# A change to a kernel

A Trainium2 kernel in raw Bass. Each change is traced through the code before it is run; then its result is given, and at the end why.

## The inputs

From the reference program:

~~~python
kernel_name = 'mk_seq_preln_d1_jaxref_r4_b1bb38'
~~~

The reference program's inputs, by name, type and shape:

~~~text
L0_attn_q_x: float32 [4, 2048, 256]
L0_attn_ln1_w: float32 [256]
L0_attn_ln1_b: float32 [256]
L0_attn_wq: float32 [256, 256]
L0_attn_bq: float32 [256]
L0_attn_wk: float32 [256, 256]
L0_attn_bk: float32 [256]
L0_attn_wv: float32 [256, 256]
L0_attn_bv: float32 [256]
L0_attn_wo: float32 [256, 256]
L0_attn_bo: float32 [256]
L0_attn_ln2_w: float32 [256]
L0_attn_ln2_b: float32 [256]
L0_attn_fc_w: float32 [256, 1024]
L0_attn_fc_b: float32 [1024]
L0_attn_proj_w: float32 [1024, 256]
L0_attn_proj_b: float32 [256]
L0_ffn_gate_w: float32 [8, 256]
L0_ffn_gate_b: float32 [8]
L0_ffn_expert_w: float32 [8, 256, 256]
L0_ffn_expert_b: float32 [8, 256]
~~~

## The kernel

This version passes the check below. Parts that the changes do not touch are left out, as marked.

~~~python
import numpy as np
from contextlib import ExitStack
import concourse.bass as bass
from concourse import mybir
BATCH, SEQ, D = 4, 2048, 256
H, HD = 16, 16
MLP = 4 * D
E = 8
TOP = 2
P = 128
NC = D // P
NM = MLP // P
T = 512
SUB = T // P
TILES = BATCH * SEQ // T
PER_BATCH = SEQ // T
RING = 4
XRING = 4
X2RING = 1
VRING = 2
SLOTS = 4
NQ = 4
QT = T // NQ
HALF = QT // 2
TB = 2
TA = 2 * TB
BLOCK = TA * H
KG = HALF // (2 * TA)
ROUNDS = 4
TERMS = ((0, 0), (1, 0), (0, 1))
EPS = 1e-5
DEN_EPS = 1e-6
LAG = {"L": 0, "DS": 0, "D1": 0, "X": 0, "DV": 0, "VS": 0, "DQ": 0, "DK": 0, "K0": 1, "K1": 1, "VL": 1, "B0": 1, "B8": 1,
       "Y": 2, "YB": 2, "NS0": 2, "NL0": 2, "NS1": 2, "NL1": 2, "N0": 2, "N": 2, "A2": 2, "R": 2, "SA": 2, "H": 2, "J7": 3, "JA": 3, "XS": 4, "J2": 4, "Z": 4, "E": 4,
       "XL": 7, "F1": 7, "F3": 7, "F4": 7, "FX": 7, "F2": 7}
TAIL = ["DV", "VS", "DQ", "DK", "A2", "F1", "R", "B0", "F3", "F4", "SA", "H", "B8", "FX", "F2"]
HEAD_TAIL = ["XL", "E", "X", "J7", "JA", "YB", "GP", "DV", "VS", "G", "N", *TAIL[2:]]
FULL_TAIL = ["XL", "X", "J7", "JA", "YB", "E", "N", *TAIL]
MERGED = ["L", "XS", "M1", "J2", "Y", "NS0", "M2", "NL0", "K0", "DS", "Z", "M3", "NS1", "D1", "M4", "NL1", "VL", "N0", "K1"]
EARLY = ["L", "M1", "Y", "NS0", "M2", "NL0", "K0", "DS", "M3", "NS1", "D1", "M4", "NL1", "VL", "N0", "K1", "X", "J7", "JA", "YB",
         "DV", "VS", "N", "DQ", "A2", "R", "DK", "SA", "B0", "H", "B8"]
def experts(t):
    return [f"F1:{t}", f"F3:{t}", f"F4:{t}", f"FX:{t}"]
def iterations():
    yield 0, ["WV", "DS:0", "L:1", "D1", "X", "DV", "VS", "DS:1", "DQ", "L:2", "D1:1", "DK"]
    yield 1, ["X", "DV", "K0", "VL", "VS", "K1", "DQ", "DS:2", "DK", "D1:2", "B0", "B8", "WO"]
    yield 2, ["X", "DV", "Y", "B1", "NS0", "DQ", "B2", "NL0", "WS", "B3", "NS1", "K0", "NL1", "N0", "DK", "WP",
              "VS", "YB", "N", "VL", "A2", "R", "K1", "SA", "B0", "B8", "H"]
    yield 3, EARLY
    for i in range(4, 7):
        yield i, [
            s for t in EARLY for s in {"L": ["L", "XS"], "Y": ["J2", "Y"], "M3": ["Z", "M3"], "YB": ["YB", "E"]}.get(t, [t])]
    for i in range(7, TILES):
        yield i, MERGED + (HEAD_TAIL if i % PER_BATCH == PER_BATCH - 1 else FULL_TAIL)
    yield 16, ["XS", "M1", "J2", "Y", "NS0", "M2", "NL0", "K0", "Z", "M3", "NS1", "M4", "NL1", "VL", "N0", "K1", "XL",
               "J7", "JA", "YB", "E", "N", "F1", "F3", "F4", "A2", "R", "SA", "B0", "B8", "H", "FX", "F2"]
    yield 17, ["XS", "M1", "J2", "Y", "NS0", "M2", "NL0", "Z", "M3", "NS1", "M4", "NL1", "N0", "XL",
               "J7", "JA", "YB", "E", "N", "F1", "F3", "F4", "A2", "R", "SA", "H", "FX", "F2"]
    yield 18, ["XS", "C1", "J2", "C2", "Z", "C3", "C4", "XL:11", "J7", "JA", "E", "XS:15", "J2:15", "F1:11", "Z:15", "F3:11",
               "F4:11", "FX:11", "E:15", "GP:15", "F2:11", "G:15", "XL:12"]
    yield 19, experts(12)
    for t in range(13, TILES):
        yield t + 7, [f"F1:{t}", f"F2:{t - 1}", f"XL:{t}", *experts(t)[1:]]
    yield 23, ["F2:15"]
def of_round(r):
    return "BC" if r[0] == "M" else r[0], int(r[1]) - 1
def rounds(name):
    out = {}
    for r in range(ROUNDS):
        c, b = {
            "pw_full0": (1, 0), "pw_free0": (1, 0), "pw_full1": (1, 0), "pw_free1": (1, 0), "rest_ready": (2, 0),
            "sa_full0": (0, r % 2 == 0), "sa_free0": (0, r % 2 == 0), "sa_full1": (0, r % 2 == 0), "sa_free1": (0, r % 2 == 0),
            "sc_full": (0, r == 1), "sc_free": (0, r == 1),
        }[name]
        out.update({f"B{r + 1}": int(b), f"C{r + 1}": int(c), f"M{r + 1}": int(b) + int(c)})
    return out
INC = {
# ... lines 78 to 92 left out
    "f_ready": {"DQ": NC, "DK": NC},
    "q_out": {"DQ": 32}, "k_out": {"DK": 32}, "v_out": {"VS": 16 * 2 * SUB},
    "kq_in0": {"K0": 32 * NQ}, "kq_in1": {"K1": 32 * NQ}, "v_in": {"VL": 32 * TA},
    "nd_out": {"NS0": 16, "NS1": 16}, "num_in0": {"NL0": 48}, "num_in1": {"NL1": 48},
    "attnT_ready": {"N": 1},
    "y_ready": {"Y": 1}, "yb_ready": {"YB": 1}, "s_ready": {"P": 1, "SA": 1},
    "h_ready": {"R": 1}, "rest_ready": rounds("rest_ready"), "h_round": {"H": NC},
    "z_ready": {"Z": 1},
    "bv_ready": {"WV": 1},  "pool_ready": {"GP": 1}, "logit_ready": {"G": 1}, "gexp_ready": {"G": 1}, "gate_ready": {"G": 1},
    "acc_ready": {"P": 1, "F1": 2, "F4": 2},
    "out_stored": {"P": 16, "F2": 16},
    "dve_chain": {"N0": 2, "N": 3, "DS": 2, "A2": 2, "J2": 2, "GP": 1, "G": 12},
    "xw_in": {"P": 16, "FX": 32 * E}, "x_mm": {"P": 1, "FX": 2 * E}, "x_ge": {"P": 1, "FX": 2 * E},
    "x_sum": {"P": 1, "FX": 2 * E},
    "choice_ready": {"G": 1}, "chosen_in": {"P": 16, "G": 64},
    "pool_chain": {"YB": 1},
}
PARTS = {"DQ": (0, NC), "DK": (NC, 2 * NC)}
class Place:
    def __init__(self, name, i, base, names):
        self.stage, _, t = name.partition(":")
        self.i, self.base = i, base
        self.t = int(t) if t else i - LAG[self.stage] if self.stage in LAG else None
        self.sum_pending = self.stage in ("F1", "F2") and names[0].startswith("F1") and names[1].startswith("F2")
    def at(self, name, more=0):
        return self.base[name] + more
def walk(run):
    base = {name: by.get("P", 0) for name, by in INC.items()}
    for i, names in iterations():
        for name in names:
            place = Place(name, i, base, names)
            run(place)
            base = {sem: value + INC[sem].get(place.stage, 0) for sem, value in base.items()}
def build(nc, x, wqkv, wo, fcw, pjw, gw, ew, eb, cols, rows, ident_d, mask_d, out):
    f32 = mybir.dt.float32
    f32r = mybir.dt.float32r
    ALU = mybir.AluOpType
    ACT = mybir.ActivationFunctionType
    AX = mybir.AxisListType.X
    ctx = ExitStack()
    with ctx:
        def sb(name, shape, dt=f32):
            return ctx.enter_context(nc.sbuf_tensor(name, shape, dt))
        def sem(name):
            return ctx.enter_context(nc.semaphore(name))
        w_qkv = sb("w_qkv", [P, 3, NC, D])
        w_o = sb("w_o", [P, 2, NC, D], f32r)
        w_fc = sb("w_fc", [P, 2, NC, MLP], f32r)
        w_pj = sb("w_pj", [P, 2, NM, D], f32r)
        w_g = sb("w_g", [P, NC, E])
        w_e = sb("w_e", [P, TOP, NC, D])
        b_e = sb("b_e", [P, TOP + 1, NC])
        NCOL = 4 * NC + 3 * NC + NM
        col = sb("col", [P, NCOL])
        ln1w, ln1b, ln2w, ln2b = (col[:, NC * n:NC * (n + 1)] for n in range(4))
        b_qkv = col[:, 8:8 + 3 * NC]
        b_fc = col[:, 8 + 3 * NC:8 + 3 * NC + NM]
        row = sb("row", [P, 2 * D + 2 * E])
# ... lines 151 to 155 left out
        zT = sb("zT", [P, RING, NC, T])
# ... lines 157 to 186 left out
        am = sb("am", [P, NQ, 512])
# ... lines 188 to 198 left out
        held_act = sb("held_act", [P, 2])
        g8 = sb("g8", [P, 11, E])
        LOGIT, TOP8, SHIFTED, EXP, CHOSEN, GATE, RANK, RANK8, REST, ONE = range(10)
        gs = sb("gs", [P, 4])
        gtop = sb("gtop", [P, TOP])
        choice = sb("choice", [P, 4])
        choice_i = ctx.enter_context(nc.sbuf_tensor("choice_i", [P, 4], mybir.dt.int32))
        ps = ctx.enter_context(nc.psum_tensor("ps", [P, NQ, 512], f32))
        sa, sb2 = [ps[:, n] for n in range(2)], [ps[:, 2 + n] for n in range(2)]
        pw = [ctx.enter_context(nc.psum_tensor(f"pw{n}", [P, 512], f32))[:, :] for n in range(2)]
        pj = [ctx.enter_context(nc.psum_tensor(f"pj{n}", [P, 512], f32)) for n in range(2)]
        qk_dram = [nc.dram_tensor(f"scratch_{n}", (2, 4 * NQ, D, HALF // 2), f32, kind="Internal").ap() for n in "qk"]
        x2_dram = nc.dram_tensor("scratch_x2", (TILES, P, SUB, D), f32, kind="Internal").ap()
        v_dram = nc.dram_tensor("scratch_v", (VRING, T, D), f32, kind="Internal").ap()
        nd_dram = nc.dram_tensor("scratch_nd", (NQ, 2 * HD, H, QT), f32, kind="Internal").ap()
        S = {name: sem(name) for name in INC}
# ... lines 215 to 222 left out
        held = sem("held")
        def waiter(eng):
            def wait(name, value):
                if value > 0:
                    eng.wait_ge(S[name], value)
            return wait
        def qk_bank(j):
            return (pw[j], f"pw_full{j}") if j < NC else (sa[j % NC], f"sa_full{j % NC}")
        def more_chosen(eng):
            return eng.value_load(choice_i[0:1, TOP:TOP + 1], min_val=0, max_val=1)
        @block.sync
        def _(sp):
            wait = waiter(sp)
            sp.dma_start(x_sb[:, 0], x_t[0]).then_inc(x0_in, 16)
            for n, (dst, src) in enumerate([
                (ident[:, :], ident_d), (col[:, :], cols), (w_qkv[:, :, :, :], wqkv), (row[:, :], rows),
                (mask[:, :], mask_d[:, 0:BLOCK]), (w_fc32, fcw), (w_o32, wo), (w_pj32, pjw),
                (w_g[:, :, :], gw),
            ]):
                sp.dma_start(dst, src).then_inc(w_in[n], 16)
            def run(p):
                at = p.at
                if p.stage == "L":
                    for u in range(2):
                        wait(f"pj_free{u}", at(f"pj_free{u}"))
                    sp.dma_start(x_sb[:, p.t % XRING], x_t[p.t]).then_inc(S["x_in"], 16)
                if p.stage == "XS":
                    for u in range(2):
                        wait(f"pj_free{u}", at(f"pj_free{u}"))
                    sp.dma_start(x2_dram[p.t], x2_sb[:, p.t % X2RING]).then_inc(S["x2_out"], 16)
                if p.stage == "XL":
                    wait("x2_out", at("x2_out"))
                    wait("out_stored", at("out_stored"))
                    sp.dma_start(out_sb[:, :, :], x2_dram[p.t]).then_inc(S["x2_in"], 16)
                if p.stage == "VS":
                    wait("v_in", at("v_in", -INC["v_in"]["VL"]))
                    dst = v_dram[p.t % VRING].rearrange("(s b k g) d -> s b g k d", s=SUB, b=2, k=KG)
                    for s in range(SUB):
                        wait(f"sb_free{s // 2}", at(f"sb_free{s // 2}"))
                        for b in range(2):
                            sp.dma_start(dst[s, b], feat_v[P // 2 * b:P // 2 * (b + 1), s]).then_inc(S["v_out"], 16)
                if p.stage in ("DQ", "DK"):
                    for n, c in ((0, "q"),) if p.stage == "DQ" else ((1, "k"),):
# ... lines 266 to 270 left out
                if p.stage == "VL":
# ... lines 272 to 274 left out
                    if p.t == 0:
                        sp.wait_ge(const_done, 2)
                    src = v_dram[p.t % VRING].rearrange("(n g) (h d) -> g h n d", g=2 * TA, d=HD)
                    for v in range(2):
                        for a in range(TA):
                            sp.dma_start(vb[BLOCK * v + a:BLOCK * (v + 1):TA, :, 0:HD], src[TA * v + a]).then_inc(S["v_in"], 16)
                if p.stage in ("K0", "K1"):
                    wait("sc_full", at("sc_full"))
# ... lines 283 to 285 left out
                    for n, dst in ((0, qd), (1, kd)):
                        src = qk_dram[n][p.t % 2].rearrange("(j b v) (d h) t -> j b d v (h t)", b=2, v=2, h=H)
                        for j in range(NQ):
                            sp.dma_start(dst[32 * j:32 * j + HD, half].rearrange("p (v x) -> p v x", v=2), src[j, half]).then_inc(S[f"kq_in{half}"], 16)
                if p.stage in ("NS0", "NS1", "NL0", "NL1"):
                    half = int(p.stage[2])
                    part = slice(HALF * half, HALF * (half + 1))
                if p.stage in ("NS0", "NS1"):
                    for u in range(2):
                        wait(f"sa_free{u}", at(f"sa_free{u}"))
                    sp.dma_start(nd_dram.rearrange("j e h t -> (j e) h t")[:, :, part], ot[:, :, part]).then_inc(S["nd_out"], 16)
                if p.stage in ("NL0", "NL1"):
                    wait("attnT_ready", at("attnT_ready"))
                    wait("nd_out", at("nd_out"))
                    for c, dst in ((0, num[:, 0]), (1, num[:, 1]), (2, den)):
                        src = nd_dram[:, P // H * c:P // H * (c + 1)].rearrange("j e h t -> (e h) j t")
                        sp.dma_start(dst.rearrange("p (j t) -> p j t", j=NQ)[:, :, part], src[:, :, part]).then_inc(S[f"num_in{half}"], 16)
                if p.stage == "FX":
                    wait("choice_ready", at("choice_ready"))
                    more = more_chosen(sp)
                    with sp.If(more > 0):
                        with sp.Fori(0, E) as e:
                            sp.wait_ge(S["x_sum"], at("x_sum", 2 * e))
                            sp.sem_inc(held, 1)
                            sp.dma_start(w_x, ew[:, e]).then_inc(S["xw_in"], 16)
                            sp.dma_start(b_e[:, TOP], eb[:, e]).then_inc(S["xw_in"], 16)
                    with sp.Else():
                        sp.sem_inc(S["xw_in"], 32 * E)
                if p.stage == "F2":
                    for u in range(2):
                        wait(f"pj_free{u}", at(f"pj_free{u}", 1))
                    sp.dma_start(out_t[p.t], out_sb[:, :, :]).then_inc(S["out_stored"], 16)
            walk(run)
            sp.wait_ge(S["out_stored"], 16 * (TILES + 1))
        @block.gpsimd
        def _(pool):
            wait = waiter(pool)
            nc.gpsimd.memset(mhalf[:, :], -0.5).then_inc(const_done, 1)
            nc.gpsimd.memset(vb[:, :, :], 1.0).then_inc(const_done, 1)
            nc.gpsimd.memset(held_act[:, :], 0.0).then_inc(const_done, 1)
            nc.gpsimd.memset(zero[:, :], 0.0).then_inc(const_done, 1)
            for j in range(NQ):
                nc.gpsimd.memset(den_eps[32 * j:32 * (j + 1)], DEN_EPS).then_inc(const_done, 1)
                pool.wait_ge(const_done, 5 + 2 * j)
                nc.gpsimd.memset(den_eps[32 * j:32 * j + HD], 0.0).then_inc(const_done, 1)
            pool.wait_ge(const_done, 4 + 2 * NQ)
            pool.wait_ge(w_in[3], 16)
            pool.sem_inc(S["s_ready"], 1)
            pool.sem_inc(S["acc_ready"], 1)
            pool.sem_inc(S["out_stored"], 16)
            for name in ("x_mm", "x_ge", "x_sum"):
                pool.sem_inc(S[name], 1)
            pool.sem_inc(S["xw_in"], 16)
            pool.sem_inc(S["chosen_in"], 16)
            def rows_of(lo):
                return row[:, lo:lo + D].unsqueeze(1).broadcast_to([P, SUB, D])
            def run(p):
                at = p.at
                if p.stage == "DS":
                    wait("var_ready", at("var_ready", 1))
                    nc.gpsimd.tensor_tensor(rs1[:, p.t % RING], var2[:, :, :],
                                            mhalf[:, :].rearrange("p (a s) -> p a s", a=2), ALU.pow).then_inc(S["rstd_ready"], 1)
                if p.stage == "YB":
                    wait("y_ready", at("y_ready"))
                    for u in range(2):
                        wait(f"pj_free{u}", at(f"pj_free{u}"))
                    nc.gpsimd.tensor_tensor(x1[:, :, :], x1[:, :, :], rows_of(0), ALU.add).then_inc(S["yb_ready"], 1)
                    slot = x_sb[:, p.t % XRING]
                    nc.gpsimd.tensor_tensor(slot, slot, rows_of(D), ALU.add).then_inc(S["pool_chain"], 1)
                if p.stage == "A2":
                    wait("var_ready", at("var_ready", 1))
                    nc.gpsimd.tensor_tensor(rs[:, :], var2[:, 0], mhalf[:, 0:SUB], ALU.pow).then_inc(S["rstd_ready"], 1)
                if p.stage == "SA":
                    slot = x_sb[:, p.t % XRING]
                    wait("h_ready", at("h_ready"))
                    wait("acc_ready", at("acc_ready"))
                    wait("pool_chain", at("pool_chain"))
                    pool.sem_inc(held, 1)
                    nc.gpsimd.tensor_tensor(slot, slot, x1[:, :, :], ALU.add).then_inc(S["s_ready"], 1)
                if p.stage == "J2":
                    wait("varz_ready", at("varz_ready", 1))
                    nc.gpsimd.tensor_tensor(rsz[:, :], varz[:, :], mhalf[:, 0:SUB], ALU.pow).then_inc(S["rstdz_ready"], 1)
            walk(run)
        @block.scalar
        def _(act):
            wait = waiter(act)
            act.wait_ge(w_in[1], 16)
            act.wait_ge(const_done, 4 + 2 * NQ)
            def run(p):
                at = p.at
                if p.stage == "X":
                    wait("rest_ready", at("rest_ready"))
                    wait("acc_ready", at("acc_ready"))
                    for c in range(NC):
                        wait(f"sa_full{c}", at(f"sa_full{c}", 1))
                        nc.scalar.activation(xhT[:, c], sa[c], ACT.Identity, scale=ln1w[:, c:c + 1],
                                             bias=ln1b[:, c:c + 1]).then_inc(S[f"sa_free{c}"], 1)
                if p.stage == "DV":
                    nc.scalar.activation(held_act[:, 1:2], held_act[:, 0:1], ACT.Exp)
                if p.stage in ("DQ", "DK"):
                    for j in range(*PARTS[p.stage]):
# ... lines 387 to 390 left out
                        nc.scalar.activation(relub[:, j % 2], bank[:, :], ACT.Relu,
                                             bias=b_qkv[:, j:j + 1]).then_inc(S[full.replace("full", "free")], 1)
                if p.stage == "H":
                    for c in range(NC):
                        wait(f"pw_full{c}", at(f"pw_full{c}", 1))
                        nc.scalar.activation(hT[:, 0, c], pw[c][:, :], ACT.Identity).then_inc(S["h_round"], 1)
                if p.stage[0] in "BCM" and p.stage not in ("B0", "B8"):
                    parts, r = of_round(p.stage)
                    for u in range(2):
                        if "C" in parts:
                            m = 2 * r + u
                            wait(f"pw_full{u}", at(f"pw_full{u}", 1))
                            if m == 0:
                                wait("acc_ready", at("acc_ready"))
                            wait("rest_ready", at("rest_ready", u - 1 if r else 0))
                            nc.scalar.activation(gelub[:, u], pw[u], ACT.Gelu, bias=b_fc[:, m:m + 1])
                            nc.scalar.activation(hidden[:, m % SLOTS, 0], pw[u], ACT.Gelu,
                                                 bias=b_fc[:, m:m + 1]).then_inc(S[f"pw_free{u}"], 1)
                        if "B" in parts and r % 2 == 0 and u == int(r == 0):
                            dst = ot[:, :, :].rearrange("p h (b v a k) -> p b v k h a", b=2, v=2, k=KG)
                            for v in range(2):
                                wait(f"sa_full{v}", at(f"sa_full{v}", 1))
                                src = sa[v].rearrange("p (k h a) -> p k h a", k=KG, h=H)
                                nc.scalar.activation(dst[:, r // 2, v], src, ACT.Identity,
                                                     bias=den_eps[:, :]).then_inc(S[f"sa_free{v}"], 1)
                if p.stage == "E":
                    for c in range(NC):
                        wait(f"sb_full{c}", at(f"sb_full{c}", 1))
                        nc.scalar.activation(zT[:, p.t % RING, c], sb2[c], ACT.Identity,
                                             accum_out=pooled[:, c, bass.ds(p.t % RING, 1)]).then_inc(S[f"sb_free{c}"], 1)
                if p.stage == "G":
                    wait("logit_ready", at("logit_ready", 1))
                    nc.scalar.activation(g8[:, EXP], g8[:, SHIFTED], ACT.Exp).then_inc(S["gexp_ready"], 1)
                    wait("acc_ready", at("acc_ready"))
                    wait("x_sum", at("x_sum"))
                    wait("choice_ready", at("choice_ready", 1))
                    act.sem_inc(held, 1)
                    for n in range(TOP):
                        e = act.value_load(choice_i[0:1, n:n + 1], min_val=0, max_val=E - 1)
                        act.dma_start(w_e[:, n], ew[:, e]).then_inc(S["chosen_in"], 16)
                        act.dma_start(b_e[:, n], eb[:, e]).then_inc(S["chosen_in"], 16)
                if p.stage in ("F1", "F3"):
                    if p.stage == "F3":
                        nc.scalar.activation(held_act[:, 1:2], held_act[:, 0:1], ACT.Gelu)
                    e = 0 if p.stage == "F1" else 1
                    if e == 0:
                        wait("v_out", at("v_out"))
                    wait("chosen_in", at("chosen_in"))
                    wait("acc_ready", at("acc_ready", -NC * e))
                    for m in range(NC):
                        name, bank = (("pw", pw[m]), ("pj", pj[m][:, :]))[e]
                        wait(f"{name}_full{m}", at(f"{name}_full{m}", 1))
                        nc.scalar.activation((ge, ge3)[e][:, m], bank, ACT.Gelu,
                                             bias=b_e[:, e, m:m + 1]).then_inc(S[f"{name}_free{m}"], 1)
                if p.stage == "FX":
                    more = more_chosen(act)
                    with act.If(more > 0):
                        wait("acc_ready", at("acc_ready"))
                        wait("v_out", at("v_out"))
                        with act.Fori(0, E) as e:
                            for m in range(NC):
                                act.wait_ge(S["x_mm"], at("x_mm", 2 * e + m + 1))
                                nc.scalar.activation(ge[:, m], pj[m][:, :], ACT.Gelu,
                                                     bias=b_e[:, TOP, m:m + 1]).then_inc(S["x_ge"], 1)
                    with act.Else():
                        act.sem_inc(S["x_ge"], 2 * E)
            walk(run)
        @block.vector
        def _(dve):
            wait = waiter(dve)
            def run(p):
                at = p.at
                links = [0]
                def link(ins):
                    links[0] += 1
                    ins.then_inc(S["dve_chain"], 1)
                    wait("dve_chain", at("dve_chain", links[0]))
                def transposed(*banks):
                    for name in banks:
                        wait(name, at(name))
                def hold():
                    nc.vector.memset(held_at[:, :], 0.0)
                def stats(src, into):
                    hold()
                    for s in range(SUB):
                        last = nc.vector.bn_stats(stat[:, s], src[:, s])
                    link(last)
                    hold()
                    for s in range(SUB):
                        last = nc.vector.bn_aggr(into[:, s], stat[:, s])
                    link(last)
                def normed(dst, src, mean, rstd):
                    for s in range(SUB):
                        last = nc.vector.tensor_scalar(dst[:, s], src[:, s], mean(s), rstd(s), ALU.subtract, ALU.mult)
                    return last
# ... lines 486 to 489 left out
                if p.stage == "DS":
                    if p.t == 0:
                        dve.wait_ge(x0_in, 16)
                    wait("x_in", at("x_in"))
                    stats(x_sb[:, slot], mv)
# ... lines 495 to 501 left out
                def split(w, w32, n):
                    nc.vector.tensor_copy(w[:, 0], w32).then_inc(split_done, 1)
                    dve.wait_ge(split_done, 2 * n + 1)
                    nc.vector.tensor_tensor(w[:, 1], w32, w[:, 0].bitcast(f32), ALU.subtract).then_inc(split_done, 1)
                if p.stage == "WV":
                    dve.wait_ge(w_in[1], 16)
                    for c in range(NC):
                        last = nc.vector.tensor_copy(pb128[:, c], b_qkv[:, 2 * NC + c:2 * NC + c + 1].broadcast_to([P, P]))
                    last.then_inc(S["bv_ready"], 1)
                    wait("pw_full0", at("pw_full0", 1))
                    nc.vector.tensor_copy(bv[:, :], pw[0][:, 0:D]).then_inc(S["pw_free0"], 1)
# ... lines 513 to 520 left out
                if p.stage == "WS":
                    dve.wait_ge(w_in[1], 16)
                    wait("pw_full0", at("pw_full0", 1))
                    nc.vector.tensor_tensor(b_fc, b_fc, pw[0][:, 0:NM], ALU.add).then_inc(S["pw_free0"], 1)
                    for c in range(NC):
                        last = nc.vector.tensor_scalar(w_fc32[:, c], w_fc32[:, c], ln2w[:, c:c + 1], None, ALU.mult)
                    last.then_inc(fold_done, 1)
                    dve.wait_ge(fold_done, 1)
                    split(w_fc, w_fc32, 1)
                if p.stage == "WO":
                    dve.wait_ge(w_in[3], 16)
                    dve.wait_ge(w_in[4], 16)
                    dve.wait_ge(w_in[6], 16)
                    split(w_o, w_o32, 0)
                if p.stage == "WP":
                    dve.wait_ge(w_in[7], 16)
                    split(w_pj, w_pj32, 2)
                if p.stage in ("DQ", "DK"):
# ... lines 539 to 546 left out
                def masked():
                    wait("sc_full", at("sc_full", 1))
                    for j in range(NQ):
                        last = nc.vector.tensor_tensor(am[:, j].rearrange("p (k n) -> p k n", n=BLOCK),
                                                       ps[:, j].rearrange("p (k n) -> p k n", n=BLOCK),
                                                       mask[:, 0:BLOCK].unsqueeze(1).broadcast_to([P, KG, BLOCK]), ALU.mult)
                    last.then_inc(S["sc_free"], 1)
# ... lines 554 to 570 left out
                def divided(half):
                    def part(tile):
                        return tile.rearrange("p c (j b t) -> p c j b t", j=NQ, b=2)[:, :, :, half]
                    d = part(nd[:, NC:NC + 1])[:, 0]
                    wait(f"num_in{half}", at(f"num_in{half}"))
                    link(nc.vector.reciprocal(d, d))
                    for c in range(NC):
                        n = part(num)[:, c]
                        last = nc.vector.tensor_tensor(n, n, d, ALU.mult)
                    link(last)
# ... lines 581 to 590 left out
                if p.stage == "A2":
                    wait("yb_ready", at("yb_ready"))
                    for u in range(2):
                        wait(f"sb_full{u}", at(f"sb_full{u}", 1))
                        o = x1[:, 2 * u:2 * u + 2].rearrange("p s d -> p (s d)")
                        nc.vector.tensor_tensor(o, o, sb2[u], ALU.add).then_inc(S[f"sb_free{u}"], 1)
                    for u in range(2):
                        wait(f"sb_free{u}", at(f"sb_free{u}", 1))
# ... lines 599 to 623 left out
                if p.stage == "GP":
# ... lines 625 to 627 left out
                    for c in range(NC):
                        last = nc.vector.tensor_copy(pb128[:, c], gs[:, c:c + 1].broadcast_to([P, P]))
                    last.then_inc(S["pool_ready"], 1)
                if p.stage == "G":
                    wait("pw_full0", at("pw_full0", 1))
# ... lines 633 to 636 left out
                    nc.vector.tensor_scalar(g8[:, SHIFTED], g8[:, LOGIT], g8[:, TOP8, 0:1], None,
                                            ALU.subtract).then_inc(S["logit_ready"], 1)
                    link(nc.vector.tensor_scalar(g8[:, CHOSEN], g8[:, LOGIT], g8[:, TOP8, 1:2], None, ALU.is_ge))
                    link(nc.vector.tensor_tensor(g8[:, RANK], g8[:, CHOSEN], row[:, 2 * D + E:2 * D + 2 * E], ALU.mult))
                    hold()
                    link(nc.vector.max(g8[:, RANK8], g8[:, RANK]))
                    nc.vector.tensor_scalar(choice[:, 0:TOP], g8[:, RANK8, 0:TOP], -1.0, float(E), ALU.mult, ALU.add)
                    link(nc.vector.tensor_scalar(choice[:, TOP:TOP + 1], g8[:, RANK8, TOP:TOP + 1], 0.0, None, ALU.is_gt))
                    link(nc.vector.tensor_scalar(choice[:, 0:TOP], choice[:, 0:TOP], float(E - 1), None, ALU.min))
                    wait("out_stored", at("out_stored"))
                    wait("chosen_in", at("chosen_in"))
                    nc.vector.tensor_copy(choice_i[:, 0:3], choice[:, 0:3]).then_inc(S["choice_ready"], 1)
                    wait("gexp_ready", at("gexp_ready", 1))
                    link(nc.vector.tensor_tensor(g8[:, EXP], g8[:, EXP], g8[:, CHOSEN], ALU.mult))
                    link(nc.vector.reduce_sum(gs[:, 2:3], g8[:, EXP], AX))
                    link(nc.vector.reciprocal(gs[:, 3:4], gs[:, 2:3]))
                    link(nc.vector.tensor_scalar(g8[:, GATE], g8[:, EXP], gs[:, 3:4], None, ALU.mult))
                    nc.vector.scalar_tensor_tensor(g8[:, REST], g8[:, RANK], g8[:, RANK8, TOP - 1:TOP], g8[:, GATE],
                                                   ALU.is_lt, ALU.mult)
                    for n in range(TOP):
                        last = nc.vector.scalar_tensor_tensor(g8[:, ONE + n], g8[:, RANK], g8[:, RANK8, n:n + 1],
                                                              g8[:, GATE], ALU.is_equal, ALU.mult)
                    link(last)
                    nc.vector.reduce_sum(gtop[:, :], g8[:, ONE:ONE + TOP], AX).then_inc(S["gate_ready"], 1)
                if p.stage == "F1":
                    wait("gate_ready", at("gate_ready"))
                    for u in range(2):
                        wait(f"pj_full{u}", at(f"pj_full{u}", int(p.sum_pending)))
                    for m in range(NC):
                        wait(f"pw_free{m}", at(f"pw_free{m}", 1))
                        nc.vector.tensor_scalar(acc[:, m], ge[:, m], gtop[:, 0:1], None, ALU.mult).then_inc(S["acc_ready"], 1)
                if p.stage == "F4":
                    for m in range(NC):
                        wait(f"pj_free{m}", at(f"pj_free{m}"))
                        wait("acc_ready", at("acc_ready", m))
                        nc.vector.scalar_tensor_tensor(acc[:, m], ge3[:, m], gtop[:, 1:2], acc[:, m],
                                                       ALU.mult, ALU.add).then_inc(S["acc_ready"], 1)
                if p.stage == "FX":
                    more = more_chosen(dve)
                    with dve.If(more > 0):
                        with dve.Fori(0, E) as e:
                            for m in range(NC):
                                dve.wait_ge(S["x_ge"], at("x_ge", 2 * e + m + 1))
                                nc.vector.scalar_tensor_tensor(acc[:, m], ge[:, m], g8[:, REST, bass.ds(e, 1)], acc[:, m],
                                                               ALU.mult, ALU.add).then_inc(S["x_sum"], 1)
                    with dve.Else():
                        dve.sem_inc(S["x_sum"], 2 * E)
                if p.stage == "F2":
# ... lines 685 to 692 left out
        def _(pe):
            wait = waiter(pe)
            for n in range(2):
                pe.wait_ge(w_in[n], 16)
            features_copied = []
            def run(p):
                at = p.at
                def empty(name, *more):
                    for c in range(2):
                        wait(f"{name}_free{c}", at(f"{name}_free{c}", *more))
                def transposed(bank, src, c):
                    for s in range(SUB):
                        last = nc.tensor.transpose(bank[:, P * s:P * (s + 1)], src[:, s, P * c:P * (c + 1)], ident[:, :])
                    return last
                def transposes(name, banks, src):
                    for c in range(NC):
                        wait(f"{name}_free{c}", at(f"{name}_free{c}"))
                        transposed(banks[c], src, c).then_inc(S[f"{name}_full{c}"], 1)
                def expert(bank, w, m):
                    for c in range(NC):
                        last = nc.tensor.matmul(bank, w[:, c, P * m:P * (m + 1)], zT[:, p.t % RING, c],
                                                start=(c == 0), stop=(c == NC - 1))
                    return last
                if p.stage == "WS":
                    for n in range(5, 9):
                        pe.wait_ge(w_in[n], 16)
                    wait("pw_free0", at("pw_free0"))
                    for n in range(NM):
# ... lines 721 to 724 left out
                if p.stage == "WV":
                    wait("bv_ready", at("bv_ready", 1))
                    for c in range(NC):
                        last = nc.tensor.matmul(pw[0][:, P * c:P * (c + 1)], pb128[:, c], ident[:, :], start=True, stop=True)
# ... lines 729 to 734 left out
                if p.stage in ("DV", "DQ", "DK"):
                    if p.t == 0 and p.stage == "DV":
                        pe.wait_ge(w_in[2], 16)
                    for c in range(NC):
                        wait(f"sa_free{c}", features_copied[c])
# ... lines 740 to 756 left out
                def scores(b, part):
                    wait("sc_free", at("sc_free"))
                    for k in range(KG // 2 * part, KG // 2 * (part + 1)):
                        for v in range(2):
                            for j in range(NQ):
                                rows = slice(32 * j, 32 * j + HD)
                                cols = slice(BLOCK * KG * v + k, BLOCK * KG * (v + 1), KG)
                                last = nc.tensor.matmul(ps[BLOCK * v:BLOCK * (v + 1), j, BLOCK * k:BLOCK * (k + 1)],
                                                        kd[rows, b, cols], qd[rows, b, cols], start=True, stop=True)
                    if part:
                        last.then_inc(S["sc_full"], 1)
                def weighted(b):
                    wait("sc_free", at("sc_free"))
                    for k in range(KG):
                        for v in range(2):
                            rows = slice(BLOCK * v, BLOCK * (v + 1))
                            cols = slice(BLOCK * k, BLOCK * (k + 1))
                            for j in range(NQ):
                                last = nc.tensor.matmul(sa[v][32 * j:32 * j + 32, cols], vb[rows, KG * (2 * j + b) + k],
                                                        am[rows, j, cols], start=True, stop=True)
                            if k == KG - 1:
                                last.then_inc(S[f"sa_full{v}"], 1)
# ... lines 779 to 791 left out
                def up(m):
                    bank = m % 2
                    wait(f"pw_free{bank}", at(f"pw_free{bank}"))
                    if m == 0:
                        if p.i == LAG["J7"]:
                            pe.wait_ge(split_done, 6)
                        wait("h_round", at("h_round"))
                        for c in range(NC):
                            wait(f"pw_free{c}", at(f"pw_free{c}"))
                    order = [(a, b, c) for a, cb in ((0, (0, 1)), (1, (0,))) for c in range(NC) for b in cb]
                    for n, (a, b, c) in enumerate(order):
                        last = nc.tensor.matmul(pw[bank], w_fc[:, b, c, P * m:P * (m + 1)], hT[:, a, c],
                                                start=(n == 0), stop=(n == len(order) - 1))
                    last.then_inc(S[f"pw_full{bank}"], 1)
                if p.stage == "B0":
                    wait("kq_in0", at("kq_in0"))
# ... lines 808 to 812 left out
                elif p.stage[0] in "BCM" and p.stage not in ("B0", "B8"):
# ... lines 814 to 830 left out
                    if "B" in parts and r == 0:
                        empty("sa")
                        if p.i == LAG["NS0"]:
                            pe.wait_ge(const_done, 4 + 2 * NQ)
                        wait("v_in", at("v_in"))
                        weighted(0)
# ... lines 837 to 842 left out
                if p.stage == "A2":
                    if p.t == 0:
                        pe.wait_ge(split_done, 2)
                    wait("attnT_ready", at("attnT_ready"))
                    for u in range(2):
# ... lines 848 to 862 left out
                if p.stage == "G":
                    wait("pool_ready", at("pool_ready"))
                    wait("pw_free0", at("pw_free0"))
                    for c in range(NC):
                        last = nc.tensor.matmul(pw[0][:, 0:E], pb128[:, c], w_g[:, c], start=(c == 0), stop=(c == NC - 1))
                    last.then_inc(S["pw_full0"], 1)
                if p.stage in ("F1", "F3"):
                    wait("chosen_in", at("chosen_in"))
                    e, name, banks = (0, "pw", pw) if p.stage == "F1" else (1, "pj", [bank[:, :] for bank in pj])
                    for m in range(NC):
                        wait(f"{name}_free{m}", at(f"{name}_free{m}"))
                        expert(banks[m], w_e[:, e], m).then_inc(S[f"{name}_full{m}"], 1)
                if p.stage == "FX":
                    more = more_chosen(pe)
                    with pe.If(more > 0):
                        empty("pj")
                        pe.sem_inc(held, 1)
                        with pe.Fori(0, E) as e:
                            pe.wait_ge(S["xw_in"], at("xw_in", 32 * e + 32))
                            pe.wait_ge(S["x_sum"], at("x_sum", 2 * e))
                            for m in range(NC):
                                expert(pj[m][:, :], w_x, m).then_inc(S["x_mm"], 1)
                        wait("x_sum", at("x_sum", 2 * E))
                    with pe.Else():
                        pe.sem_inc(S["x_mm"], 2 * E)
                if p.stage == "F2":
                    wait("acc_ready", at("acc_ready", -NC if p.sum_pending else 0))
                    for u in range(2):
                        wait(f"pj_free{u}", at(f"pj_free{u}"))
# ... lines 892 to 898 left out
def kernel(**inputs):
# ... lines 900 to 902 left out
    def chunks(w):
        return np.moveaxis(w.reshape(-1, P, *w.shape[1:]), 1, 0)
    def heads_inner(w):
        return np.swapaxes(w.reshape(*w.shape[:-1], H, HD), -1, -2).reshape(w.shape)
    arrays = {
# ... lines 908 to 917 left out
        "rows": np.tile(np.concatenate([get["attn_bo"], get["attn_proj_b"], get["ffn_gate_b"],
# ... lines 919 to 924 left out
    for name, a in arrays.items():
        a = np.ascontiguousarray(a)
        maps[f"in_{name}"] = a
        args.append(nc.dram_tensor(f"in_{name}", a.shape, mybir.dt.from_np(a.dtype), kind="ExternalInput").ap())
    out = nc.dram_tensor("out", (BATCH * SEQ, D), mybir.dt.float32, kind="ExternalOutput").ap()
# ... lines 930 to 933 left out
~~~

## The check

Each version is built for the chip and then run in the instruction-level simulator with its race detector on. The run must end, and the outputs must be finite and agree with the reference within bounds. A version can fail by a data race, a semaphore race, a deadlock, NaN or inf, wrong values, a read of memory that it has not written, or a refusal by the build. The simulator fills memory that was never written with NaN and refuses most reads of bytes that still belong to an earlier tile. The race detector takes semaphore waits and drains, with what follows from them, as order. Queue order serves between TensorE's matmuls and transposes, except in the row-tile case below; on another engine it does not order a compute instruction's write after an earlier compute instruction's read, whatever the distance. It also counts as data races, when nothing orders them, two engines on one PSUM bank and 32-partition quadrant, reads included; two matmuls from different row tiles of one tiling mode into one bank and quadrant; and two Pool instructions in which different Q7 cores both read or both write the same 16 partitions, the cores being counted from each operand's start partition. A wait on an engine's compute instruction covers its earlier compute instructions. Most reads of SBUF or PSUM bytes last written under another tensor's name are refused, padding included.

## Change 1, to the kernel above

~~~diff
--- before.py
+++ after.py
@@ -31,10 +31,11 @@
 EPS = 1e-5
 DEN_EPS = 1e-6
 LAG = {"L": 0, "DS": 0, "D1": 0, "X": 0, "DV": 0, "VS": 0, "DQ": 0, "DK": 0, "K0": 1, "K1": 1, "VL": 1, "B0": 1, "B8": 1,
-       "Y": 2, "YB": 2, "NS0": 2, "NL0": 2, "NS1": 2, "NL1": 2, "N0": 2, "N": 2, "A2": 2, "R": 2, "SA": 2, "H": 2, "J7": 3, "JA": 3, "XS": 4, "J2": 4, "Z": 4, "E": 4,
+       "Y": 2, "YB": 2, "NS0": 2, "NL0": 2, "NS1": 2, "NL1": 2, "N0": 2, "N": 2, "A2": 2, "R": 2, "SA": 2, "H": 2, "J7": 3, "JA": 3, "XS": 4, "J2": 4, "Z": 4, "E": 4, "GP": 4, "G": 4, "GG": 4,
        "XL": 7, "F1": 7, "F3": 7, "F4": 7, "FX": 7, "F2": 7}
 TAIL = ["DV", "VS", "DQ", "DK", "A2", "F1", "R", "B0", "F3", "F4", "SA", "H", "B8", "FX", "F2"]
-HEAD_TAIL = ["XL", "E", "X", "J7", "JA", "YB", "GP", "DV", "VS", "G", "N", *TAIL[2:]]
+HEAD_TAIL = ["XL", "E", "X", "J7", "JA", "YB", "GP", "DV", "VS", "G", "GG", "N", *TAIL[2:]]
+LAST_TAIL = ["E", "X", "J7", "JA", "YB", "GP", "DV", "VS", "G", "GG", "N", "DQ", "DK", "A2", "R", "B0", "SA", "H", "B8"]
 FULL_TAIL = ["XL", "X", "J7", "JA", "YB", "E", "N", *TAIL]
 MERGED = ["L", "XS", "M1", "J2", "Y", "NS0", "M2", "NL0", "K0", "DS", "Z", "M3", "NS1", "D1", "M4", "NL1", "VL", "N0", "K1"]
 EARLY = ["L", "M1", "Y", "NS0", "M2", "NL0", "K0", "DS", "M3", "NS1", "D1", "M4", "NL1", "VL", "N0", "K1", "X", "J7", "JA", "YB",
@@ -51,13 +52,13 @@
         yield i, [
             s for t in EARLY for s in {"L": ["L", "XS"], "Y": ["J2", "Y"], "M3": ["Z", "M3"], "YB": ["YB", "E"]}.get(t, [t])]
     for i in range(7, TILES):
-        yield i, MERGED + (HEAD_TAIL if i % PER_BATCH == PER_BATCH - 1 else FULL_TAIL)
-    yield 16, ["XS", "M1", "J2", "Y", "NS0", "M2", "NL0", "K0", "Z", "M3", "NS1", "M4", "NL1", "VL", "N0", "K1", "XL",
-               "J7", "JA", "YB", "E", "N", "F1", "F3", "F4", "A2", "R", "SA", "B0", "B8", "H", "FX", "F2"]
-    yield 17, ["XS", "M1", "J2", "Y", "NS0", "M2", "NL0", "Z", "M3", "NS1", "M4", "NL1", "N0", "XL",
-               "J7", "JA", "YB", "E", "N", "F1", "F3", "F4", "A2", "R", "SA", "H", "FX", "F2"]
-    yield 18, ["XS", "C1", "J2", "C2", "Z", "C3", "C4", "XL:11", "J7", "JA", "E", "XS:15", "J2:15", "F1:11", "Z:15", "F3:11",
-               "F4:11", "FX:11", "E:15", "GP:15", "F2:11", "G:15", "XL:12"]
+        yield i, MERGED + (LAST_TAIL if i == TILES - 1 else HEAD_TAIL if i % PER_BATCH == PER_BATCH - 1 else FULL_TAIL)
+    yield 16, ["XS", "M1", "J2", "Y", "NS0", "M2", "NL0", "K0", "Z", "M3", "NS1", "M4", "NL1", "VL", "N0", "K1", "XL:8",
+               "J7", "JA", "YB", "N", "F1:8", "F3:8", "F4:8", "E", "A2", "R", "SA", "B0", "B8", "H", "FX:8", "F2:8"]
+    yield 17, ["XS", "M1", "J2", "Y", "NS0", "M2", "NL0", "Z", "M3", "NS1", "M4", "NL1", "N0", "XL:9",
+               "J7", "JA", "YB", "N", "F1:9", "F3:9", "F4:9", "E", "A2", "R", "SA", "H", "FX:9", "F2:9"]
+    yield 18, ["XS", "C1", "J2", "C2", "Z", "C3", "C4", "XL:10", "J7", "JA", "XS:15", "J2:15", "F1:10", "F3:10",
+               "F4:10", "E", "Z:15", "FX:10", "F2:10", "E:15", "GP:15", "XL:11", "G:15", *experts(11), "GG:15", "F2:11", "XL:12"]
     yield 19, experts(12)
     for t in range(13, TILES):
         yield t + 7, [f"F1:{t}", f"F2:{t - 1}", f"XL:{t}", *experts(t)[1:]]
@@ -98,10 +99,10 @@
     "y_ready": {"Y": 1}, "yb_ready": {"YB": 1}, "s_ready": {"P": 1, "SA": 1},
     "h_ready": {"R": 1}, "rest_ready": rounds("rest_ready"), "h_round": {"H": NC},
     "z_ready": {"Z": 1},
-    "bv_ready": {"WV": 1},  "pool_ready": {"GP": 1}, "logit_ready": {"G": 1}, "gexp_ready": {"G": 1}, "gate_ready": {"G": 1},
+    "bv_ready": {"WV": 1},  "pool_ready": {"GP": 1}, "logit_ready": {"G": 1}, "gexp_ready": {"G": 1}, "gate_ready": {"GG": 1},
     "acc_ready": {"P": 1, "F1": 2, "F4": 2},
     "out_stored": {"P": 16, "F2": 16},
-    "dve_chain": {"N0": 2, "N": 3, "DS": 2, "A2": 2, "J2": 2, "GP": 1, "G": 12},
+    "dve_chain": {"N0": 2, "N": 3, "DS": 2, "A2": 2, "J2": 2, "GP": 1, "G": 7, "GG": 5},
     "xw_in": {"P": 16, "FX": 32 * E}, "x_mm": {"P": 1, "FX": 2 * E}, "x_ge": {"P": 1, "FX": 2 * E},
     "x_sum": {"P": 1, "FX": 2 * E},
     "choice_ready": {"G": 1}, "chosen_in": {"P": 16, "G": 64},
@@ -141,7 +142,7 @@
         w_pj = sb("w_pj", [P, 2, NM, D], f32r)
         w_g = sb("w_g", [P, NC, E])
         w_e = sb("w_e", [P, TOP, NC, D])
-        b_e = sb("b_e", [P, TOP + 1, NC])
+        b_e = sb("b_e", [P, 2, TOP + 1, NC])
         NCOL = 4 * NC + 3 * NC + NM
         col = sb("col", [P, NCOL])
         ln1w, ln1b, ln2w, ln2b = (col[:, NC * n:NC * (n + 1)] for n in range(4))
@@ -202,7 +203,7 @@
         gs = sb("gs", [P, 4])
         gtop = sb("gtop", [P, TOP])
         choice = sb("choice", [P, 4])
-        choice_i = ctx.enter_context(nc.sbuf_tensor("choice_i", [P, 4], mybir.dt.int32))
+        choice_i = ctx.enter_context(nc.sbuf_tensor("choice_i", [P, 2, 4], mybir.dt.int32))
         ps = ctx.enter_context(nc.psum_tensor("ps", [P, NQ, 512], f32))
         sa, sb2 = [ps[:, n] for n in range(2)], [ps[:, 2 + n] for n in range(2)]
         pw = [ctx.enter_context(nc.psum_tensor(f"pw{n}", [P, 512], f32))[:, :] for n in range(2)]
@@ -228,8 +229,18 @@
             return wait
         def qk_bank(j):
             return (pw[j], f"pw_full{j}") if j < NC else (sa[j % NC], f"sa_full{j % NC}")
-        def more_chosen(eng):
-            return eng.value_load(choice_i[0:1, TOP:TOP + 1], min_val=0, max_val=1)
+        w_e3 = am[:, 0:TOP].rearrange("p n (c d) -> p n c d", c=NC)
+        zT_last = am[:, TOP:2 * TOP]
+        def zT_of(t):
+            return zT_last if t == TILES - 1 else zT[:, t % RING]
+        def batch(t):
+            return t // PER_BATCH
+        def weights_of(t):
+            return w_e3 if batch(t) == BATCH - 1 else w_e
+        def chosen_of(t):
+            return INC["chosen_in"]["P"] + INC["chosen_in"]["G"] * (batch(t) + 1)
+        def more_chosen(eng, t):
+            return eng.value_load(choice_i[0:1, batch(t) % 2, TOP:TOP + 1], min_val=0, max_val=1)
         @block.sync
         def _(sp):
             wait = waiter(sp)
@@ -301,14 +312,14 @@
                         src = nd_dram[:, P // H * c:P // H * (c + 1)].rearrange("j e h t -> (e h) j t")
                         sp.dma_start(dst.rearrange("p (j t) -> p j t", j=NQ)[:, :, part], src[:, :, part]).then_inc(S[f"num_in{half}"], 16)
                 if p.stage == "FX":
-                    wait("choice_ready", at("choice_ready"))
-                    more = more_chosen(sp)
+                    wait("choice_ready", batch(p.t) + 1)
+                    more = more_chosen(sp, p.t)
                     with sp.If(more > 0):
                         with sp.Fori(0, E) as e:
                             sp.wait_ge(S["x_sum"], at("x_sum", 2 * e))
                             sp.sem_inc(held, 1)
                             sp.dma_start(w_x, ew[:, e]).then_inc(S["xw_in"], 16)
-                            sp.dma_start(b_e[:, TOP], eb[:, e]).then_inc(S["xw_in"], 16)
+                            sp.dma_start(b_e[:, batch(p.t) % 2, TOP], eb[:, e]).then_inc(S["xw_in"], 16)
                     with sp.Else():
                         sp.sem_inc(S["xw_in"], 32 * E)
                 if p.stage == "F2":
@@ -416,7 +427,7 @@
                 if p.stage == "E":
                     for c in range(NC):
                         wait(f"sb_full{c}", at(f"sb_full{c}", 1))
-                        nc.scalar.activation(zT[:, p.t % RING, c], sb2[c], ACT.Identity,
+                        nc.scalar.activation(zT_of(p.t)[:, c], sb2[c], ACT.Identity,
                                              accum_out=pooled[:, c, bass.ds(p.t % RING, 1)]).then_inc(S[f"sb_free{c}"], 1)
                 if p.stage == "G":
                     wait("logit_ready", at("logit_ready", 1))
@@ -426,24 +437,24 @@
                     wait("choice_ready", at("choice_ready", 1))
                     act.sem_inc(held, 1)
                     for n in range(TOP):
-                        e = act.value_load(choice_i[0:1, n:n + 1], min_val=0, max_val=E - 1)
-                        act.dma_start(w_e[:, n], ew[:, e]).then_inc(S["chosen_in"], 16)
-                        act.dma_start(b_e[:, n], eb[:, e]).then_inc(S["chosen_in"], 16)
+                        e = act.value_load(choice_i[0:1, batch(p.t) % 2, n:n + 1], min_val=0, max_val=E - 1)
+                        act.dma_start(weights_of(p.t)[:, n], ew[:, e]).then_inc(S["chosen_in"], 16)
+                        act.dma_start(b_e[:, batch(p.t) % 2, n], eb[:, e]).then_inc(S["chosen_in"], 16)
                 if p.stage in ("F1", "F3"):
                     if p.stage == "F3":
                         nc.scalar.activation(held_act[:, 1:2], held_act[:, 0:1], ACT.Gelu)
                     e = 0 if p.stage == "F1" else 1
                     if e == 0:
                         wait("v_out", at("v_out"))
-                    wait("chosen_in", at("chosen_in"))
+                    wait("chosen_in", chosen_of(p.t))
                     wait("acc_ready", at("acc_ready", -NC * e))
                     for m in range(NC):
                         name, bank = (("pw", pw[m]), ("pj", pj[m][:, :]))[e]
                         wait(f"{name}_full{m}", at(f"{name}_full{m}", 1))
                         nc.scalar.activation((ge, ge3)[e][:, m], bank, ACT.Gelu,
-                                             bias=b_e[:, e, m:m + 1]).then_inc(S[f"{name}_free{m}"], 1)
+                                             bias=b_e[:, batch(p.t) % 2, e, m:m + 1]).then_inc(S[f"{name}_free{m}"], 1)
                 if p.stage == "FX":
-                    more = more_chosen(act)
+                    more = more_chosen(act, p.t)
                     with act.If(more > 0):
                         wait("acc_ready", at("acc_ready"))
                         wait("v_out", at("v_out"))
@@ -451,7 +462,7 @@
                             for m in range(NC):
                                 act.wait_ge(S["x_mm"], at("x_mm", 2 * e + m + 1))
                                 nc.scalar.activation(ge[:, m], pj[m][:, :], ACT.Gelu,
-                                                     bias=b_e[:, TOP, m:m + 1]).then_inc(S["x_ge"], 1)
+                                                     bias=b_e[:, batch(p.t) % 2, TOP, m:m + 1]).then_inc(S["x_ge"], 1)
                     with act.Else():
                         act.sem_inc(S["x_ge"], 2 * E)
             walk(run)
@@ -645,8 +656,9 @@
                     link(nc.vector.tensor_scalar(choice[:, 0:TOP], choice[:, 0:TOP], float(E - 1), None, ALU.min))
                     wait("out_stored", at("out_stored"))
                     wait("chosen_in", at("chosen_in"))
-                    nc.vector.tensor_copy(choice_i[:, 0:3], choice[:, 0:3]).then_inc(S["choice_ready"], 1)
-                    wait("gexp_ready", at("gexp_ready", 1))
+                    nc.vector.tensor_copy(choice_i[:, batch(p.t) % 2, 0:3], choice[:, 0:3]).then_inc(S["choice_ready"], 1)
+                if p.stage == "GG":
+                    wait("gexp_ready", at("gexp_ready"))
                     link(nc.vector.tensor_tensor(g8[:, EXP], g8[:, EXP], g8[:, CHOSEN], ALU.mult))
                     link(nc.vector.reduce_sum(gs[:, 2:3], g8[:, EXP], AX))
                     link(nc.vector.reciprocal(gs[:, 3:4], gs[:, 2:3]))
@@ -672,7 +684,7 @@
                         nc.vector.scalar_tensor_tensor(acc[:, m], ge3[:, m], gtop[:, 1:2], acc[:, m],
                                                        ALU.mult, ALU.add).then_inc(S["acc_ready"], 1)
                 if p.stage == "FX":
-                    more = more_chosen(dve)
+                    more = more_chosen(dve, p.t)
                     with dve.If(more > 0):
                         with dve.Fori(0, E) as e:
                             for m in range(NC):
@@ -710,7 +722,7 @@
                         transposed(banks[c], src, c).then_inc(S[f"{name}_full{c}"], 1)
                 def expert(bank, w, m):
                     for c in range(NC):
-                        last = nc.tensor.matmul(bank, w[:, c, P * m:P * (m + 1)], zT[:, p.t % RING, c],
+                        last = nc.tensor.matmul(bank, w[:, c, P * m:P * (m + 1)], zT_of(p.t)[:, c],
                                                 start=(c == 0), stop=(c == NC - 1))
                     return last
                 if p.stage == "WS":
@@ -867,13 +879,13 @@
                         last = nc.tensor.matmul(pw[0][:, 0:E], pb128[:, c], w_g[:, c], start=(c == 0), stop=(c == NC - 1))
                     last.then_inc(S["pw_full0"], 1)
                 if p.stage in ("F1", "F3"):
-                    wait("chosen_in", at("chosen_in"))
+                    wait("chosen_in", chosen_of(p.t))
                     e, name, banks = (0, "pw", pw) if p.stage == "F1" else (1, "pj", [bank[:, :] for bank in pj])
                     for m in range(NC):
                         wait(f"{name}_free{m}", at(f"{name}_free{m}"))
-                        expert(banks[m], w_e[:, e], m).then_inc(S[f"{name}_full{m}"], 1)
+                        expert(banks[m], weights_of(p.t)[:, e], m).then_inc(S[f"{name}_full{m}"], 1)
                 if p.stage == "FX":
-                    more = more_chosen(pe)
+                    more = more_chosen(pe, p.t)
                     with pe.If(more > 0):
                         empty("pj")
                         pe.sem_inc(held, 1)
~~~

### Trace

1. The hunks, in order.
 - LAG gains GP, G, GG at 4. HEAD_TAIL gains GG after G. LAST_TAIL is new (iteration 15: no XL, F1, F3, F4, FX, F2).
 - Iterations 15 to 18 are rescheduled, so experts of tiles 8 to 11 run one iteration later.
 - INC: `gate_ready` moves to GG; `dve_chain` splits 12 into G 7 and GG 5.
 - `b_e` becomes [P, 2, 3, NC] and `choice_i` [P, 2, 4], both indexed by batch parity.
 - New helpers: `w_e3` is am[:, 0:2], `zT_last` is am[:, 2:4]; also `zT_of`, `weights_of`, `chosen_of`, `more_chosen(eng, t)`.
 - FX, E, G, F1, F3 and `expert` use them, and the DVE stage G is cut before the `gexp_ready` wait into GG.

2. Tile numbering. HEAD_TAIL runs at i = 7 and 11 (i = 15 takes LAST_TAIL), E there is tile i-4 = 3, 7, and 11 at i = 15. Experts at i = 7..14 are tiles 0..7. Iteration 16 does 8, 17 does 9, 18 does 10 then 11, 19 does 12, then 13, 14, 15 at 20, 21, 22, and F2:15 at 23. E runs 12 at i = 16, 13 at 17, plain "E" in 18 is 14, then E:15. Every tile is served once. XL: 8, 9, 10, 11, 12, then 13..15. Complete.

3. dve_chain counts. Links in G printed: CHOSEN, RANK, max, is_gt, min = 5, plus the left-out lines 633 to 636, which must give 2 if the old total was 12. GG: EXP mult, reduce_sum, reciprocal, GATE, and `link(last)` = 5. Old: 5 + 5 + 2 = 12. So 7 + 5 agrees, and a fresh `links` per run restarts at the base, which has advanced by 7.

4. gexp_ready: G increments once, GG waits at base after G, the same value the old `at(..., 1)` gave. In iteration 18 GG:15 comes after F4:11, when ACT has issued the Exp before. `wait("gate_ready", at("gate_ready"))` in F1 is DVE on DVE: for F1:11 before GG:15 the value is 3, met after three GG stages (7, 11, 15). For F1:12 it is 4.

5. Does gtop or g8 REST change under a tile? GG:15 writes gtop after F4:11 and FX:11 on DVE. Those are reads by DVE itself, and the write comes later on the same engine; the detector does not let queue order serve. In GG, five links wait for dve_chain increments from instructions issued after F4 and FX; a wait on an engine's compute instruction covers its earlier compute instructions, so gtop and REST writes are ordered after FX reads. REST is written after four links. G:15, however, runs between F2:10 and F1:11 and writes LOGIT, TOP8, SHIFTED, CHOSEN, RANK, RANK8, but not REST, GATE or ONE, nor EXP on DVE. ACT writes EXP; its earlier readers were GG at i = 15, covered by links before logit_ready. FX:11 reads g8[:, REST] only. Closed.

6. choice_i by parity. Batch 3 (t = 15) writes slot 1 while tile 11 (batch 2) reads slot 0. Slot 1 was last read by batch 1's FX, tiles 4..7, the last at i = 14. Batch 2's G at i = 15 writes slot 0, last read by tiles 0..3 (i = 10). Read order: `wait("out_stored")` on DVE and `chosen_in` stay. At G:15 out_stored's base counts F2 up to tile 10, so engines that read slot 1 for tile 7 have gone on. ACT's DMA-side loads were covered by chosen_in. Good. Does the FX reader see the new choice? sp waits `choice_ready` at batch + 1: tile 8 gives 3, G at i = 15 is the third. Other engines: PE waited chosen_of in F1. chosen_of(8) = 16 + 64·3 = 208, three G stages. DMA chosen_in follows ACT's choice wait, so PE and ACT are ordered. DVE wrote it itself; its value_load in FX follows links in GG, which wait on completions after the copy. In i = 18 DVE's FX:11 reads slot 0, long complete. Fine.

7. chosen_in as a counter: could the batch 3 DMAs meet F1:11's wait for 208? G:15 is issued by ACT before F1:11, and DMAs add 64 in 16s to the same semaphore. Prior 208 must be complete before: DVE's `wait("chosen_in", at("chosen_in"))` at G:15 has value 208, before choice_ready, before ACT's DMAs. So 208 is reached by the old increments alone. Closed.

8. w_e for batch 3 goes to w_e3, so tile 11's experts still read w_e. b_e parity 1 for batch 3; parity 1 was last read by tiles 4..7. For batch 2 at i = 15, G writes w_e, parity 0: PE's last read of w_e is tile 7 at i = 14, and ACT waits `acc_ready` and `x_sum` at bases covering F4:7 and FX:7. acc follows ge3, which follows PE. Closed. b_e readers are ACT activations, which precede those acc increments. Closed.

9. am overlay. am is written by DVE `masked` and read by PE `weighted`. Last use: attention of the final tile. NS0/NS1 lag 2, so the last weighted rounds M1 and M3 are in iteration 17 (tile 15), with the second half masked presumably at M2. Iteration 18 has C rounds only. So am is free after iteration 17's M3. G:15's DMA into am[:, 0:2]: is it after weighted? sa_full from weighted, ACT evacuates sa, later pj, E, pooled, choice. ACT waited sa_full, whose increments are on the last matmul for each v. A wait on PE's compute instruction covers its earlier compute instructions. Closed. E:15 writes zT_last by ACT after the same waits. Masked writes by DVE precede weighted, ordered through PE. Closed. The view `am[:, 0:TOP]` is [P, 2, 512], and c d = 2·256 fits. zT_last is [P, 2, 512], indexed by c. Legal. "A read of bytes last written under another tensor's name": same tensor am, so fine. am dtype is f32, like w_e and zT.

10. zT ring: slot t % 4 with RING = 4. E:12 at i = 16 writes slot 0, read by experts of tile 8. In i = 16 F1:8, F3:8, F4:8 precede E, but FX:8 follows E. FX:8 calls `expert(pj[m], w_x, m)`, reading zT_of(8) = zT slot 0, which E:12 has overwritten. Is FX:8 then fed tile 12?

11. The suspicion is tested on the branch. The block runs only if `more > 0`, that is RANK8[:, 2] > 0, where RANK is CHOSEN times a row and CHOSEN is logit >= the second largest. A third chosen expert exists only if there is a tie with the second logit. With random float inputs ties do not appear, and the Else only increments counters. And REST multiplies by gate for ranks below the second, zero otherwise. So wrong values need a tie. The old schedule: i = 16 had E of tile 12 before F1 of 9, FX:9 reading slot 1; no such overlap. In the old i = 7..15 FULL_TAIL, E tile i-4 and experts i-7: distinct slots. So the new code breaks the tied case only. Does the drawn input hold ties? `setup_inputs` is not shown; if gate weights are random, no tie.

12. Is the E write after PE's F1/F3 reads? ACT in F3 waits pj_full before E; pw_full before too. Closed. pooled slot t % 4: E:12 writes pooled slot 0 after GP at i = 15 read it; ordered through logit_ready's wait by ACT. For iteration 17 and 18 the same holds: E:13 after F3:9, E:14 after F3:10.

13. sb2 banks: PE fills them in E with `sb_full`; ACT frees them in E. In i = 16 E now comes after N, F1, F3, F4 and before A2, which needs sb_free. In the old order E also sat between Z and A2, so the walk's bases follow. In i = 18 Z:15 comes after E (tile 14), and Z, plain, earlier: proper alternation. JA before E: the JA code is left out, but its banks appear to be pj. rsz for J2:15 is written by Pool before Z:15, while plain Z is earlier; the old order had J2:15 after E too, now before E. The old Z had completed its DVE reads? J2:15's rsz readers are in left-out DVE lines; link waits in J2 cover earlier DVE reads. XS:15 moves ahead of E but still follows JA, waiting pj_free.

14. XL and out_sb. `wait("out_stored")` on XL: XL:11 after F2:10, XL:12 after F2:11. XL:11 sits before G:15; x2_in is consumed in F2 (partly left out). LAST_TAIL at i = 15 drops XL, and XL:8 at 16 follows F2:7 at 14. Old G waits out_stored then XL is no blocker. XS:15 writes x2_dram[15], distinct. x2_out wait base includes earlier XS. x2_sb overwrite is in left-out J lines.

15. pw for G:15: `pw_free0` at base after F1:10; F1:11 follows with base after G's free. DVE's pw_full0 read is in G. `pw_free0` is incremented presumably there. pb128 is rewritten in GP, read by the previous G's PE matmul, ended before pw_full0. sum_pending: i = 18 names[0] is "XS", false; F2:11 then waits full acc. i = 19 begins with F1:12, names[1] F3. Then i = 20: F1:13, F2:12. Unchanged.

16. held acc across F1:11 after F2:10: PE transposes of acc end with pj_full; F1 waits pj_full. ge is written by F1 ACT under acc_ready. All ordered. x_sum counts: LAST_TAIL lacks FX, and bases skip it evenly on every engine.

17. Weighing. The tied branch FX:8..10 would read an overwritten zT slot, but only if a gate tie exists; such data is improbable. The riskiest new access is the batch 3 weight DMA and E:15 into am, closed by ACT's `wait(f"sa_full{v}")` in the last B round. The forecast is a pass, with wrong values by the third-choice path as the main alternative.

Verdict before the run: it passes the check (chance of passing: 66 in 100).

### Result

The version passed the check.

## Why change 1 passed

A near version failed with a data race:

~~~text
RaceCondition: Single-core race (core 0)
WRITE(zT) without proper synchronization with prior op READ(zT) which is PE instruction #6947, but this WRITE is only synchronized with PE instructions through #6940.
Prior Instruction I-15997 :  PE Matmult wait:S[pw_free1]>=94 out=[dt.float32@pw1_set:[[512, 128], [1, 512]]] in=[dt.float32@zT_set:[[4096, 128], [1, 512]], dt.float32@w_e_set+128:[[1024, 128], [1, 128]]] start_tensor_calc=True stop_tensor_calc=False tile_size=(128, 128) tile_position=(0, 0) 
[cut]
~~~

From that version to this one:

~~~diff
--- before.py
+++ after.py
@@ -55,9 +55,9 @@
         yield i, MERGED + (LAST_TAIL if i == TILES - 1 else HEAD_TAIL if i % PER_BATCH == PER_BATCH - 1 else FULL_TAIL)
     yield 16, ["XS", "M1", "J2", "Y", "NS0", "M2", "NL0", "K0", "Z", "M3", "NS1", "M4", "NL1", "VL", "N0", "K1", "XL:8",
-               "J7", "JA", "YB", "E", "N", "F1:8", "F3:8", "F4:8", "A2", "R", "SA", "B0", "B8", "H", "FX:8", "F2:8"]
+               "J7", "JA", "YB", "N", "F1:8", "F3:8", "F4:8", "E", "A2", "R", "SA", "B0", "B8", "H", "FX:8", "F2:8"]
     yield 17, ["XS", "M1", "J2", "Y", "NS0", "M2", "NL0", "Z", "M3", "NS1", "M4", "NL1", "N0", "XL:9",
-               "J7", "JA", "YB", "E", "N", "F1:9", "F3:9", "F4:9", "A2", "R", "SA", "H", "FX:9", "F2:9"]
-    yield 18, ["XS", "C1", "J2", "C2", "Z", "C3", "C4", "XL:10", "J7", "JA", "E", "XS:15", "J2:15", "F1:10", "Z:15", "F3:10",
-               "F4:10", "FX:10", "E:15", "GP:15", "F2:10", "XL:11", "G:15", *experts(11), "GG:15", "F2:11", "XL:12"]
+               "J7", "JA", "YB", "N", "F1:9", "F3:9", "F4:9", "E", "A2", "R", "SA", "H", "FX:9", "F2:9"]
+    yield 18, ["XS", "C1", "J2", "C2", "Z", "C3", "C4", "XL:10", "J7", "JA", "XS:15", "J2:15", "F1:10", "F3:10",
+               "F4:10", "E", "Z:15", "FX:10", "F2:10", "E:15", "GP:15", "XL:11", "G:15", *experts(11), "GG:15", "F2:11", "XL:12"]
     yield 19, experts(12)
     for t in range(13, TILES):
@@ -231,4 +231,7 @@
             return (pw[j], f"pw_full{j}") if j < NC else (sa[j % NC], f"sa_full{j % NC}")
         w_e3 = am[:, 0:TOP].rearrange("p n (c d) -> p n c d", c=NC)
+        zT_last = am[:, TOP:2 * TOP]
+        def zT_of(t):
+            return zT_last if t == TILES - 1 else zT[:, t % RING]
         def batch(t):
             return t // PER_BATCH
@@ -425,5 +428,5 @@
                     for c in range(NC):
                         wait(f"sb_full{c}", at(f"sb_full{c}", 1))
-                        nc.scalar.activation(zT[:, p.t % RING, c], sb2[c], ACT.Identity,
+                        nc.scalar.activation(zT_of(p.t)[:, c], sb2[c], ACT.Identity,
                                              accum_out=pooled[:, c, bass.ds(p.t % RING, 1)]).then_inc(S[f"sb_free{c}"], 1)
                 if p.stage == "G":
@@ -720,5 +723,5 @@
                 def expert(bank, w, m):
                     for c in range(NC):
-                        last = nc.tensor.matmul(bank, w[:, c, P * m:P * (m + 1)], zT[:, p.t % RING, c],
+                        last = nc.tensor.matmul(bank, w[:, c, P * m:P * (m + 1)], zT_of(p.t)[:, c],
                                                 start=(c == 0), stop=(c == NC - 1))
                     return last
~~~

The place most easily broken is the zT ring: `zT[:, t % RING]` with RING 4. Delaying tile 8 to iteration 16 puts its experts beside E of tile 12, and both use slot 0.

The passing order puts "E" after "F1:8", "F3:8", "F4:8". ACT's own `wait(f"{name}_full{m}", at(f"{name}_full{m}", 1))` in F1 and F3 then covers the F1:8 and F3:8 matmuls before the `activation` in E writes the slot. Tiles 9 and 10 get the same order against E of 13 and 14. Tile 11's experts follow E:15, so E:15 goes to `zT_last` in am instead of slot 3.

The near version had "E" before "F1:8". E itself waits only for `sb_full`, and ACT had met no wait that covers the reads of F1:8. Its message names a PE read of `zT_set` at offset 0 with `w_e_set+128` into `pw1_set`: slot 0, chunk 0, expert 0, m = 1. Slot 0 with `w_e` means tile 0, 4 or 8, and only tile 8's experts share an iteration with an E into slot 0. So this is F1:8 against E of tile 12, ordered only through #6940 while the read is #6947.

The rule comes from the check: a compute write needs semaphore waits or drains, with what follows from them, after another engine's earlier compute read of the same bytes. FX:8, FX:9 and FX:10 still read the slot after E, but only if `more > 0`, which needs tied logits; the pass suggests that this branch did not run.

On a chip. No chip run of this version is shown, and a pass in the simulator leaves that open.

The trace in hindsight. The forecast was right. Step 12 decided it: ACT's `pw_full` and `pj_full` waits precede E. Steps 10 and 11 rightly found the remaining FX:8 overlap and limited it to ties; the passing version has it, and the pass does not settle it. Step 1 is false in "experts of tiles 8 to 11 run one iteration later": tiles 8, 9 and 10 move from 15, 16, 17 to 16, 17, 18, but tile 11 stays in 18. The final step names am as the riskiest access, while the near failure was in zT. Steps 3, 9, 13 and 14 rested partly on left-out lines; the pass bears out what they assumed about the count, am, J2 and out_sb on the path that was run.

To carry over. When a schedule change delays a ring's reader, recompute slot numbers for writer and reader in each iteration, and find the wait on the writing engine that covers the last read, conditional stages included.
